# A change to a kernel

A Trainium2 kernel in raw Bass. Each change is traced through the code before it is run; then its result is given, and at the end why.

## The inputs

From the reference program:

~~~python
kernel_name = 'mk_metaformer_d1_conv_nchw256_r2_3d605d'
~~~

The reference program's inputs, by name, type and shape:

~~~text
x: float32 [16, 128, 32, 32]
L0_conv_m1_Win: float32 [2048, 1024]
L0_conv_m1_convw: float32 [1024, 1, 4]
L0_conv_m1_convb: float32 [1024]
L0_conv_m1_Wx: float32 [68, 1024]
L0_conv_m1_Wdt: float32 [1024, 64]
L0_conv_m1_bdt: float32 [1024]
L0_conv_m1_Alog: float32 [1024, 2]
L0_conv_m1_D: float32 [1024]
L0_conv_m1_Wout: float32 [1024, 1024]
L0_conv_m2_Win: float32 [2048, 1024]
L0_conv_m2_convw: float32 [1024, 1, 4]
L0_conv_m2_convb: float32 [1024]
L0_conv_m2_Wx: float32 [68, 1024]
L0_conv_m2_Wdt: float32 [1024, 64]
L0_conv_m2_bdt: float32 [1024]
L0_conv_m2_Alog: float32 [1024, 2]
L0_conv_m2_D: float32 [1024]
L0_conv_m2_Wout: float32 [1024, 1024]
L0_conv_ln1_g: float32 [1024]
L0_conv_ln1_b: float32 [1024]
L0_conv_ln2_g: float32 [1024]
L0_conv_ln2_b: float32 [1024]
L0_conv_W_mid: float32 [128, 128]
L0_conv_W_spa: float32 [1024, 1024]
L0_conv_b_spa: float32 [1024]
L0_conv_W_res: float32 [128, 128]
L0_ffn_W_gat: float32 [128, 16]
L0_ffn_att_src: float32 [4, 4]
L0_ffn_att_dst: float32 [4, 4]
L0_ffn_b_gat: float32 [16]
L0_ffn_ln_gamma: float32 [16]
L0_ffn_ln_beta: float32 [16]
L0_ffn_W1: float32 [4, 128, 256]
L0_ffn_b1: float32 [4, 256]
L0_ffn_W2: float32 [4, 256, 128]
L0_ffn_b2: float32 [4, 128]
L0_ffn_edge_index: int32 [2, 524288]
~~~

## The kernel

This version passes the check below. Parts that the changes do not touch are left out, as marked.

~~~python
from contextlib import ExitStack
import concourse.bass as bass
from concourse import mybir
ALU = mybir.AluOpType
ACT = mybir.ActivationFunctionType
AX = mybir.AxisListType
F32 = mybir.dt.float32
BF16 = mybir.dt.bfloat16
I32 = mybir.dt.int32
P = 128
LOG_P = 7
B, C, S = 16, 128, 1024
# ... lines 13 to 21 left out
NE = 524288
BINS = M // P
HEADS, EXP = 4, 4
# ... lines 25 to 33 left out
LAST_KEY = 0x60000000
KEY_LAST = 14
# ... lines 36 to 38 left out
FR = 64
LOG_FR = 6
LOG_2FR = 7
FD = 48
# ... lines 43 to 48 left out
SUMS = HEADS * (EXP + 1)
OUTS = SUMS + HEADS
class Chain:
    def __init__(self, eng, sem, base=0):
        self.eng, self.sem, self.base, self.n = eng, sem, base, 0
    def mark(self, ins):
        self.n += 1
        ins.then_inc(self.sem, 1)
        return self.n
    def wait(self, mark):
        self.eng.wait_ge(self.sem, self.base + mark)
    def __call__(self, ins, wait_apart=None):
        self.n += 1
        ins.then_inc(self.sem, 1)
        if wait_apart:
            wait_apart(self.eng, (self.sem, self.base + self.n))
        else:
            self.eng.wait_ge(self.sem, self.base + self.n)
    def end(self, per):
        assert self.n == per, (self.n, per)
def sort_plan():
    plan = []
    for k in range(1, LOG_E + 1):
        if k >= LOG_F:
            plan.append((FLIP, LOG_F - 1, k - LOG_F))
        if k > LOG_F:
            plan.append((TURN, LOG_F - 1, 0))
            plan += [(UP, LOG_F - 1, b) for b in range(k - LOG_F - 1, -1, -1)]
            plan += [(UP, LOG_F - 1 if b < LOG_F - 1 else b - 1, b) for b in range(LOG_F - 1, LOG_P - 1, -1)]
            plan.append((TURN, LOG_F - 1, 0))
        for b in range((LOG_P if k > LOG_F else k) - 1, -1, -1):
# ... lines 80 to 97 left out
PRE_TICKS = (2,) * 4 + (4, 5) * 6
EARLY_TICKS = (4,) * 15
TICKS = 3
PACKETS = 7
# ... lines 102 to 108 stand in the diff
AHEAD = 8
RES = 8
CH = QW // P
def image_end(n):
    return KC * (n // 4) + OUT_AT + (KC * (n % 4) + KC - 1) // UNITS
def sort_places(plan):
    stages, groups = {}, {}
    tick, turn, last = 0, 0, None
# ... lines 117 to 121 left out
    for n, (kind, _, _) in enumerate(plan):
        if kind == TURN:
            t, q = last
            first = PACKETS * (t + 1) + TURN_LAG[min(q, TICKS - 1)]
            for g in range(KF // QW):
                groups[divmod(first + g, PACKETS)] = (turn, g)
            turn += 1
# ... lines 129 to 140 left out
def program(nc, a, stop=99):
# ... lines 142 to 144 left out
    def sem(name):
        return ctx.enter_context(nc.semaphore(name))
# ... lines 147 to 149 left out
    with ctx:
        stage = ctx.enter_context(ExitStack())
        def sb(name, shape, dt, where=None):
            return (where or ctx).enter_context(nc.sbuf_tensor(name, shape, dt))
        def ps(name, shape, dt, where=None):
            return (where or ctx).enter_context(nc.psum_tensor(name, shape, dt))
        sorted_d, first_d, len_d, sums_d, r_d, sz_d, xt_d, v_d, tab_d = (
            scr[k] for k in ("sorted", "first", "len", "sums", "r", "sz", "xt", "v", "tab"))
        s_passed = sem("s_passed")
        def wait_apart(eng, *waits):
            for sem_, n in waits:
                eng.wait_ge(sem_, n)
            eng.sem_inc(s_passed, 1)
        ident = sb("ident", [P, P], F32)
        eps5 = sb("eps5", [P, 1], F32)
        eps6 = sb("eps6", [P, 1], F32)
        places = sb("places", [P, 4], F32)
        row_pos, b_pos, end_at = (places[:, n:n + 1] for n in range(3))
# ... lines 168 to 173 stand in the diff
        tokens = tok_t[:].rearrange("p b n -> p (b n)")
        x2_d = scr["x2"]
        s_const = sem("s_const")
        x_in = a["x"].rearrange("b c h w -> b c (h w)")
        plan = sort_plan()
        stages, groups = sort_places(plan)
        turns = [n for n, step in enumerate(plan) if step[0] == TURN]
        done_at = [0]
        for kind, _, _ in plan:
            done_at.append(done_at[-1] + {UP: 4, BOTH: 4, FLIP: 2, TURN: 0}[kind])
        def keys_in(n):
            return sum(1 for kind, _, _ in plan[:n] if kind != FLIP) % 2
        def half_done(n, half):
            kind, s, _ = plan[n - 1]
            return done_at[n - 1] + (done_at[n] - done_at[n - 1]) // 2 * (half + 1) if s == LOG_F - 1 else done_at[n]
        with ExitStack() as st, nc.Block() as block:
            w = [{k: a[f"m{m}_{k}"] for k in ("WinT", "convw", "convb", "WxT", "WdtT", "bdt", "Alog", "D", "WoutT")}
# ... lines 191 to 220 left out
            part_i = sb("part_i", [P, 1], I32, st)
            gray_i = sb("gray_i", [P, 1], I32, st)
            bit_i = sb("bit_i", [P, 8], I32, st)
# ... lines 224 to 226 left out
            row_i = sb("row_i", [P, 3], I32, st)
# ... lines 228 to 242 left out
            raw = [act[:, 2].rearrange("p k n -> p (k n)").bitcast(I32),
                   xT[:, 1].rearrange("p k n -> p (k n)").bitcast(I32)]
# ... lines 245 to 327 left out
            firsts_at = {(e, (1, 2, 4, 2)[n % 4]): n for n, e in enumerate(ends)}
            roots_at = {(e + (n % 4 == 2), (1, 2, 0, 2)[n % 4]): n for n, e in enumerate(ends)}
            seconds_at = {(e + (n % 4 > 0), (3, 0, 2, 0)[n % 4]): n for n, e in enumerate(ends)}
            mids_at = {(e + 1 + (n % 4 == 2), (3, 6, 3, 6)[n % 4]): n for n, e in enumerate(ends[:B])}
            outs_at = {e + 1 + (n % 4 == 2): n for n, e in enumerate(ends)}
            rests_at = {e - (n % 4 != 2): n for n, e in enumerate(ends) if n >= B}
# ... lines 334 to 338 left out
            pad = spare[0:1, 4 * P:5 * P].bitcast(I32)
# ... lines 340 to 353 left out
            def _(sp):
# ... lines 355 to 378 left out
                def load_ln(m):
                    for to, name in ((ln_g, "g"), (ln_b, "b")):
                        sp.dma_start(to, a[f"ln{m + 1}_{name}"].rearrange("(o n) -> o n", o=1).partition_broadcast(P)
# ... lines 382 to 389 left out
                def store_rows(b):
                    if 0 <= b < B:
                        sp.wait_ge(s_row, b + 1)
                        with nc.allow_non_contiguous_dma(reason="a row of the table to a node"):
# ... lines 394 to 442 left out
                for t in range(STEPS):
# ... lines 444 to 496 left out
                    if t == SEARCH - 1:
# ... lines 498 to 500 left out
                        sp.dma_start(sorted_d[0:NE, :].rearrange("(p c) o -> p (c o)", p=P),
                                     last_keys.bitcast(I32)).then_inc(s_stored, 16)
                        sp.wait_ge(s_const, 3)
                        for n in range(PADS):
                            sp.dma_start(sorted_d[NE + n * P:NE + (n + 1) * P, :].rearrange("(o c) x -> o (c x)", o=1),
# ... lines 506 to 520 left out
                    if t == TOK_AT - 2:
# ... lines 522 to 526 left out
                        for n, name in enumerate(("att_src", "att_dst")):
# ... lines 528 to 534 left out
            def _(g):
# ... lines 536 to 540 left out
                g.iota(part_i[:], pattern=[[0, 1]], base=0, channel_multiplier=1)
                g.wait_ge(s_const, 1)
                g.affine_select(out=ident[:], in_=ident[:], compare_op=ALU.not_equal, fill=1.0, base=0,
                                pattern=[[-1, P]], channel_multiplier=1).then_inc(s_const, 1)
# ... lines 545 to 548 left out
                for x in range(3):
                    if x == 2:
                        g.wait_ge(s_rowi, 2)
                    g.indirect_dma_start(row_of[x].bitcast(I32), None,
                                         sorted_d[0:NE, :].rearrange("(r c) o -> r (c o)", c=KF),
# ... lines 554 to 583 left out
            def _(t_):
                def turn(place):
                    if place in groups:
                        n, g = groups[place]
                        old = keys[keys_in(turns[n])]
                        t_.wait_ge(s_cmp, half_done(turns[n], g // (GB // 2)))
                        t_.wait_ge(s_tev, n * GB + g)
                        for k in range(QW // P):
                            last = t_.transpose(turn_ps[:, k * P:(k + 1) * P],
                                                old[:, g * QW + k * P:g * QW + (k + 1) * P], ident[:])
# ... lines 594 to 700 left out
                for t in range(STEPS):
# ... lines 702 to 708 left out
                    turn((t, 0))
# ... lines 710 to 713 left out
                    turn((t, 1))
# ... lines 715 to 721 left out
                    turn((t, 2))
# ... lines 723 to 729 left out
                    turn((t, 3))
                    if t < NJ:
                        in_part(t, 1, 0)
                    turn((t, 4))
                    if t < NJ:
                        in_part(t, 1, 1)
                    turn((t, 5))
# ... lines 737 to 745 left out
                    turn((t, 6))
            @block.scalar
            def _(s_):
                def turned(place):
                    if place in groups:
                        n, g = groups[place]
                        new = keys[1 - keys_in(turns[n])]
# ... lines 753 to 755 left out
                        s_.activation(new[:, g * QW:(g + 1) * QW], turn_ps[:], ACT.Copy).then_inc(s_tev, 1)
# ... lines 757 to 802 left out
                def decay(j):
                    x, m, jj = j % 2, layer(j // KC), j % KC
                    s_.wait_ge(s_dt, j + 1)
                    for i, d in enumerate((dec0, dec1)):
# ... lines 807 to 935 left out
            def _(v):
                ck = Chain(v, s_ck)
                kc, ks, kl, kb, kt = (Chain(v, x) for x in (s_pck, s_cch, s_lch, s_bch, s_tch))
# ... lines 939 to 953 left out
                def compare(old, new, s, b, half, downward):
                    lo, hi = sides(old, s, b, half)
                    to_lo, to_hi = sides(new, s, b, half)
# ... lines 957 to 1036 left out
                def norm_second(n):
# ... lines 1038 to 1041 left out
                    v.tensor_scalar(sn, out_ps[:, 2 * (n % 2):2 * (n % 2) + 2].rearrange("p h n -> p (h n)"),
                                    mv[:, n % 2, 0:1], rstd[:, 0:1], ALU.subtract, ALU.mult).then_inc(s_ls, 1)
# ... lines 1044 to 1052 left out
                def rows_before(y):
                    ck(v.tensor_scalar(row_of[y], row_of[y], bounds[:, y:y + 1], None, ALU.is_lt))
# ... lines 1055 to 1084 left out
                ck(v.tensor_scalar(gray_i[:], part_i[:], 1, None, ALU.logical_shift_left))
                ck(v.tensor_tensor(gray_i[:], gray_i[:], part_i[:], ALU.bitwise_xor))
                for n in range(8):
                    op = v.tensor_scalar(bit_i[:, n:n + 1], gray_i[:], n, 1, ALU.logical_shift_right, ALU.bitwise_and)
                ck(op)
                v.tensor_scalar(sign[:], bit_i[:], -2.0, 1.0, ALU.mult, ALU.add)
                ck(v.tensor_scalar(bin_key[:, 0:1], part_i[:], LOG_P + KEY_DST, None, ALU.logical_shift_left))
                v.tensor_scalar(gray_i[:], part_i[:], 1.0, None, ALU.add)
                ck(v.tensor_scalar(bin_key[:, 0:1], bin_key[:, 0:1], KEY_BIAS, None, ALU.bitwise_or))
                for n, x in ((1, part_i), (2, gray_i)):
                    v.tensor_scalar(bin_key[:, n:n + 1], x[:], LOG_P + KEY_LAST, LAST_KEY, ALU.logical_shift_left,
                                    ALU.bitwise_or)
                ck(v.tensor_scalar(bin_key[:, 3:4], gray_i[:], LOG_P + KEY_DST, KEY_BIAS, ALU.logical_shift_left,
                                   ALU.bitwise_or))
# ... lines 1099 to 1101 left out
                first = keys[0][:]
                high = keys[1][:].bitcast(I32)
                v.wait_ge(s_edges, 32)
                ck(v.tensor_scalar(first, src_i, 0.0, float(M), ALU.is_lt, ALU.mult))
                v.tensor_scalar(high, dst_i, LOG_M, None, ALU.logical_shift_right)
                ck(v.tensor_tensor(first, src_i, first, ALU.add))
                v.tensor_scalar(dst_i, dst_i, M - 1, None, ALU.bitwise_and)
                ck(v.tensor_scalar(high, high, 1.0, None, ALU.min))
                ck(v.scalar_tensor_tensor(out=dst_i, in0=high, scalar=float(M), in1=dst_i, op0=ALU.mult, op1=ALU.max))
                v.scalar_tensor_tensor(out=high, in0=first, scalar=float(M - 1), in1=high, op0=ALU.is_ge, op1=ALU.max)
                ck(v.tensor_scalar(src_i, first, float(M - 1), 0.0, ALU.min, ALU.max))
                ck(v.tensor_scalar(first.bitcast(I32), dst_i, KEY_DST, KEY_BIAS | KEY_EDGE, ALU.logical_shift_left,
                                   ALU.bitwise_or))
                ck(v.tensor_tensor(first.bitcast(I32), first.bitcast(I32), src_i, ALU.bitwise_or))
                ck(v.tensor_scalar(dst_i, dst_i, KEY_LAST, LAST_KEY, ALU.logical_shift_left, ALU.bitwise_or))
                v.copy_predicated(first, high, dst_i.bitcast(F32)).then_inc(s_keys, 1)
# ... lines 1118 to 1126 left out
                for t in range(STEPS):
# ... lines 1128 to 1142 left out
                    if t == SEARCH:
                        v.wait_ge(s_first, 32)
                        for y in range(3):
                            op = v.tensor_scalar(before[:, y], firsts, bounds[:, y:y + 1], None, ALU.is_lt)
# ... lines 1147 to 1150 left out
                    if t == SEARCH + 2:
                        v.wait_ge(s_rows, 32)
                        rows_before(0)
                        v.sem_inc(s_rowi, 1)
                        rows_before(1)
                    if t == SEARCH + 3:
                        v.wait_ge(s_rows, 48)
                        rows_before(2)
                        ck(v.scalar_tensor_tensor(out=ends_f[:], in0=row_f[:], scalar=float(KF), in1=n_in[:],
                                                  op0=ALU.mult, op1=ALU.add))
                        v.sem_inc(s_len, 1)
                        v.tensor_copy(row_pos[:], ends_f[:, 0:1])
                        ck(v.tensor_copy(b_pos[:], ends_f[:, 1:2]))
                        v.tensor_copy(key_at[:], row_pos[:])
                        v.tensor_copy(b_at[:], b_pos[:])
                    if t == SEARCH + 6:
                        v.wait_ge(s_lend, 48)
# ... lines 1168 to 1174 stand in the diff
                            op = v.tensor_tensor(w_att[:, n].rearrange("p h e -> p (h e)"), w_row[:, 0:H16], att[:, n, :],
                                                 ALU.mult)
                        ck(op)
                        v.tensor_reduce(w_row[:, H16:ROW].rearrange("p (n h) -> p n h", n=2), w_att, AX.X,
                                        ALU.add).then_inc(s_wt, 1)
        ys = sb("ys", [P, SLOTS, EXP, QW], F32)
        y_d = scr["y"]
        n_last = sb("n_last", [P, BINS], F32)
        dst_n = sb("dst_n", [P, BINS, HEADS], F32)
        row_last = sb("row_last", [P, ROW], F32)
# ... lines 1185 to 1190 stand in the diff
        s_fall = sem("s_fall")
        s_fell = sem("s_fell")
        s_w = sem("s_w")
        s_packed = sem("s_packed")
# ... lines 1195 to 1214 left out
        found = tokens[:, at:at + BINS * OUTS].rearrange("p (n x) -> p n x", x=OUTS)
        at += BINS * OUTS
# ... lines 1217 to 1223 left out
        base = tokens[:, at:at + BINS * HEADS].rearrange("p (n h) -> p n h", h=HEADS)
        with ExitStack() as st, nc.Block() as block:
            F1 = FR + 1
            edge_k = sb("edge_k", [P, FR], I32, st)
            work = sb("work", [P, BINS // 8 * FR], F32, st)
            same = work[:].rearrange("p (n f) -> p n f", f=FR)
            merge_k = [work[:, n * WIDE:(n + 1) * WIDE] for n in range(2)]
            kept = work[:, 2 * WIDE:4 * WIDE].rearrange("p (x f) -> p x f", x=2)
            half_k = work[:, 4 * WIDE:5 * WIDE + 1].bitcast(I32)
            drop = work[:, 5 * WIDE + 1:6 * WIDE + 2]
            n_drop = merge_k[0]
            edge_f = work[:, 6 * WIDE + 2:6 * WIDE + 2 + FR]
            node_x = sb("node_x", [P, FR + 1], I32, st)
# ... lines 1237 to 1240 left out
            n_start_i = sb("n_start_i", [P, 2, 1], I32, st)
            rem = sb("rem", [P, 1], F32, st)
            rem_row = sb("rem_row", [1, P], F32, st)
            slots_f = sb("slots_f", [1, 1], F32, st)
            slots_i = sb("slots_i", [1, 1], I32, st)
# ... lines 1246 to 1250 left out
            bin_f = sb("bin_f", [P, 1], F32, st)
            node_i = sb("node_i", [P, FR], I32, st)
            loop_k = sb("loop_k", [P, FR], I32, st)
            edge_i = sb("edge_i", [P, FR], I32, st)
            n_edge = sb("n_edge", [P, 1], F32, st)
# ... lines 1256 to 1265 stand in the diff
            by_value = sb("by_value", [P, H16 + HEADS, FR], F32, st)
            hold0 = sb("hold0", [P, HEADS, F1], F32, st)
            hold1 = sb("hold1", [P, HEADS, F1], F32, st)
            a_dst = sb("a_dst", [P, HEADS, F1], F32, st)
            sink = sb("sink", [P, HEADS, F1], F32, st)
            logit = sb("logit", [P, HEADS, F1], F32, st)
# ... lines 1272 to 1277 stand in the diff
            run = sb("run", [P, OUTS, F1], F32, st)
            dist_f = sb("dist_f", [P, FR], F32, st)
            dist = sb("dist", [P, FR], I32, st)
            hop_ps = ps("hop_ps", [P, QW], I32, st)
            hop = hop_ps[:, 0:LOG_FR * FR].rearrange("p (b f) -> p b f", f=FR)
            b_mark = hop_ps[:, LOG_FR * FR:QW]
            one_f = sb("one_f", [P, WIDE], F32, st)
            hop_k = keep_ps[:, SUMS * F1:SUMS * F1 + WIDE].bitcast(I32)
            hop_n = keep_ps[:, SUMS * F1 + WIDE:SUMS * F1 + WIDE + LOG_2FR].bitcast(I32)
            of_last_n = got[:].rearrange("p y f x -> p (y f x)")[:, 0:BINS * H16]\
                .rearrange("p (n h e) -> p n h e", h=HEADS, e=EXP)
            sums = sb("sums", [P, 2, FR, OUTS], F32, st)
# ... lines 1290 to 1293 left out
            hid = sb("hid", [P, 2, FH, QW], F32, st)
            hid_ps = ps("hid_ps", [P, FH, QW], F32, st)
            y_ps = ps("y_ps", [P, 2, QW], F32, st)
            add_r = add[:].rearrange("p h e f -> p (h e) f")
# ... lines 1298 to 1305 stand in the diff
                sp.dma_start(w2[:], a["W2"].rearrange("e (f p) d -> p e f d", p=P)).then_inc(s_mw, 16)
                with nc.allow_non_contiguous_dma(reason="small parameters, one to a partition"):
                    sp.dma_start(b1[:], a["b1"].rearrange("e (f p) -> p e f", p=P)).then_inc(s_mw, 16)
                sp.dma_start(b2[:], a["b2"].rearrange("(o e) d -> o e d", o=1)).then_inc(s_mw, 16)
# ... lines 1310 to 1328 left out
                for used in first_sems:
                    sp.sem_clear(used)
            @block.tensor
            def _(t):
# ... lines 1333 to 1358 left out
            def _(g):
                g.iota(back[:], pattern=[[-1, FR]], base=FR - 1, channel_multiplier=0,
                       allow_small_or_imprecise_dtypes=True)
                g.iota(bin_f[:], pattern=[[0, 1]], base=0, channel_multiplier=P,
                       allow_small_or_imprecise_dtypes=True)
                g.iota(lo_cap[:], pattern=[[0, 1]], base=P, channel_multiplier=P,
                       allow_small_or_imprecise_dtypes=True)
                g.iota(sum_cap[:], pattern=[[0, 1]], base=TR - FR, channel_multiplier=TR,
                       allow_small_or_imprecise_dtypes=True).then_inc(s_gc, 1)
                def load_keys():
# ... lines 1369 to 1378 stand in the diff
                        g.indirect_dma_start(got[:, y, t, :], None, tab_d[:, :],
                                             bass.IndirectOffsetOnAxis(ap=src_at[:, y, t:t + 1], axis=0))\
                            .then_inc(s_got[y], 16)
                def append(y):
                    g.indirect_dma_start(sums_d[:, :], bass.IndirectOffsetOnAxis(ap=out_at[:, y, 0:1], axis=0),
                                         sums[:, y].rearrange("p f x -> p (f x)"), None).then_inc(s_app, 16)
                load_keys()
                load_first_last()
                g.iota(b_node[:], pattern=[[1, BINS]], base=0, channel_multiplier=BINS)
                g.memset(n_last[:], 0.0)
                g.memset(hold0[:], 0.0)
                g.memset(a_dst[:], 0.0)
                g.memset(sink[:], -BIG)
                g.memset(peak[:], 0.0)
                g.memset(logit[:], 0.0)
# ... lines 1394 to 1415 stand in the diff
                    pair(False)
                g.wait_ge(s_block, 1)
                append(1)
                wait_apart(g, (s_app, 32 * n + 32 * PAIRS + 16))
# ... lines 1420 to 1426 stand in the diff
                    v.memset(drop[:, 0:1], 0.0)
                    ck(v.tensor_scalar(node_i[:], back[:], next_lo[:, 0:1], lo_cap[:, 0:1], ALU.add, ALU.min))
                    v.tensor_scalar(node_x[:, 0:1], next_lo[:], float((KEY_BIAS >> KEY_DST) - 1), None, ALU.add)
                    ck(v.tensor_scalar(loop_k[:], node_i[:], KEY_DST, KEY_BIAS, ALU.logical_shift_left,
                                       ALU.bitwise_or))
                    cap = bin_key[:, 3:4].bitcast(F32)
                    for to, op in ((merge_k[0][:, 0:FR], ALU.min), (merge_k[0][:, FR:WIDE], ALU.max)):
                        last = v.scalar_tensor_tensor(out=to, in0=edge_k[:].bitcast(F32), scalar=cap,
                                                      in1=loop_k[:].bitcast(F32), op0=ALU.min, op1=op)
                    ck(last)
                    for n, b in enumerate(range(LOG_FR - 1, -1, -1)):
                        old = merge_k[n % 2][:].rearrange("p (m b r) -> p m b r", b=2, r=1 << b)
                        new = (merge_k[(n + 1) % 2][:] if b else kept[:, 0]).rearrange("p (m b r) -> p m b r", b=2, r=1 << b)
                        v.tensor_tensor(new[:, :, 0], old[:, :, 0], old[:, :, 1], ALU.min)
                        ck(v.tensor_tensor(new[:, :, 1], old[:, :, 0], old[:, :, 1], ALU.max))
                    merged = kept[:, 0].bitcast(I32)
                    odd, next_one = (merge_k[n][:].bitcast(I32) for n in range(2))
                    ck(v.tensor_scalar(half_k[:, 0:WIDE], merged, KEY_LAST, None, ALU.logical_shift_right))
                    v.tensor_scalar(odd, half_k[:, 0:WIDE], 1, None, ALU.bitwise_and)
                    ck(v.scalar_tensor_tensor(out=next_one, in0=half_k[:, 0:WIDE], scalar=1.0, in1=half_k[:, 1:WIDE + 1],
                                              op0=ALU.add, op1=ALU.is_equal))
                    ck(v.tensor_tensor(drop[:, 1:WIDE + 1], next_one, odd, ALU.is_gt))
                    ck(v.tensor_tensor_scan(n_drop[:], one_f[:], drop[:, 0:WIDE], 0.0, ALU.mult, ALU.add))
                    kept_i = kept[:].bitcast(I32)
                    ck(v.tensor_copy(kept_i[:, 1], n_drop[:]))
                    for b in range(LOG_FR):
                        d = 1 << b
                        ck(v.tensor_scalar(hop_k, kept_i[:, 1], b, 1, ALU.logical_shift_right, ALU.bitwise_and), wait_apart)
                        ck(v.copy_predicated(kept[:, :, 0:WIDE - d], hop_k[:, d:WIDE].unsqueeze(1)
                                             .to_broadcast([P, 2, WIDE - d]), kept[:, :, d:WIDE]))
                    merged = kept_i[:, 0, 0:FR]
                    v.tensor_scalar(src_at[:, y], merged, M - 1, None, ALU.bitwise_and)
                    v.tensor_scalar(node_x[:, 1:FR + 1], merged, KEY_DST, None, ALU.logical_shift_right)
                    ck(v.tensor_scalar(edge_i[:], merged, LOG_M, 1, ALU.logical_shift_right, ALU.bitwise_and))
                    if width < FR:
                        v.memset(starts[:, y, width:FR], 0.0)
                    v.tensor_tensor(starts[:, y, 0:width], node_x[:, 1:width + 1], node_x[:, 0:width], ALU.subtract)
                    ck(v.tensor_copy(edge_f[:], edge_i[:]))
                    v.tensor_scalar(dummy[:, y], edge_f[:], BIG, -BIG, ALU.mult, ALU.add)
                    v.tensor_reduce(n_start[:], starts[:, y, 0:width], AX.X, ALU.add)
                    ck(v.tensor_reduce(n_edge[:], edge_f[:, 0:width], AX.X, ALU.add))
                    v.tensor_copy(n_start_i[:, y], n_start[:])
# ... lines 1469 to 1477 stand in the diff
                    key = keys.bitcast(F32).unsqueeze(1).to_broadcast([P, part, FR])
                    for n in range(0, BINS, part):
                        mark = b_mark[:, n:n + part].bitcast(F32).unsqueeze(2).to_broadcast([P, part, FR])
# ... lines 1481 to 1486 stand in the diff
                    row = by_value[:]
                    start = starts[:, y]
                    v.tensor_scalar(hold0[:, :, 1:F1], spread(start, HEADS), -1.0, 1.0, ALU.mult, ALU.add)
                    ck(v.tensor_scalar(follows[:], start, -1.0, 1.0, ALU.mult, ALU.add))
                    v.tensor_scalar(sink[:, :, 1:F1], spread(start, HEADS), -BIG, None, ALU.mult)
                    ck(v.tensor_tensor_scan(dist_f[:], one_f[:, 0:FR], follows[:], 0.0, ALU.mult, ALU.add))
                    ck(v.tensor_tensor(dist[:], dist_f[:], start, ALU.mult))
                    for b in range(LOG_FR):
                        d = 1 << b
                        ck(v.tensor_scalar(hop[:, b], dist[:], b, 1, ALU.logical_shift_right, ALU.bitwise_and), wait_apart)
                        if b + 1 < LOG_FR:
                            ck(v.copy_predicated(dist[:, 0:FR - d], hop[:, b, d:FR], dist[:, d:FR]))
                    old = first_n[:, :, 0:FR]
                    for b in range(LOG_FR - 1, -1, -1):
                        d = 1 << b
                        new = (under, fall)[b % 2][:]
                        ck(v.tensor_copy(new, old), wait_apart)
                        ck(v.copy_predicated(new[:, :, d:FR], hop[:, b, d:FR].unsqueeze(1).to_broadcast([P, HEADS, FR - d]),
                                             old[:, :, 0:FR - d]))
                        old = new
                    for b in range(LOG_2FR):
                        last = v.tensor_scalar(hop_n[:, b:b + 1], n_start_i[:, y], b, 1, ALU.logical_shift_right,
                                               ALU.bitwise_and)
                    ck(v.tensor_tensor(hold1[:, :, 1:F1], old, spread(start, HEADS), ALU.mult))
                    ck(v.tensor_tensor(hold1[:, :, 1:F1], hold1[:, :, 1:F1], spread(dummy[:, y], HEADS), ALU.add))
                    ck(v.tensor_tensor_scan(flat(a_dst), flat(hold0), flat(hold1), 0.0, ALU.mult, ALU.add), wait_apart)
                    for b in range(LOG_2FR):
                        d = 1 << b
                        ck(v.copy_predicated(first_n[:, :, 0:WINDOW - d], hop_n[:, b:b + 1].unsqueeze(2)
                                             .to_broadcast([P, HEADS, WINDOW - d]), first_n[:, :, d:WINDOW]), wait_apart)
                    v.wait_ge(s_turned, 1)
                    v.sem_clear(s_turned)
                    ck(v.tensor_tensor(logit[:, :, 1:F1], row[:, H16:H16 + HEADS], a_dst[:, :, 1:F1], ALU.add))
                    ck(v.scalar_tensor_tensor(out=logit[:, :, 1:F1], in0=logit[:, :, 1:F1], scalar=0.2,
                                              in1=logit[:, :, 1:F1], op0=ALU.mult, op1=ALU.max))
                    ck(v.tensor_tensor_scan(flat(peak), flat(sink), flat(logit), 0.0, ALU.add, ALU.max))
                    v.tensor_tensor(under[:], logit[:, :, 1:F1], peak[:, :, 1:F1], ALU.subtract).then_inc(s_under, 1)
                    ck(v.tensor_tensor(fall[:], peak[:, :, 0:FR], peak[:, :, 1:F1], ALU.subtract))
                    v.scalar_tensor_tensor(out=fall[:], in0=fall[:], scalar=0.0, in1=sink[:, :, 1:F1], op0=ALU.min,
                                           op1=ALU.add).then_inc(s_fall, 1)
                    v.wait_ge(s_w, 1)
                    v.sem_clear(s_w)
                    ck(v.tensor_tensor(add[:, :, 0:EXP, 1:F1], row[:, 0:H16].rearrange("p (h e) f -> p h e f", e=EXP),
                                    add[:, :, EXP:EXP + 1, 1:F1].to_broadcast([P, HEADS, EXP, FR]), ALU.mult))
                    v.wait_ge(s_fell, 1)
                    v.sem_clear(s_fell)
                    v.wait_ge(s_free, 1)
                    v.sem_clear(s_free)
                    v.tensor_copy(run[:, SUMS:OUTS, 0:FR], peak[:, :, 0:FR])
                    ck(v.tensor_tensor_scan(run[:, 0:SUMS].rearrange("p x f -> p (x f)"), keep_r.rearrange("p x f -> p (x f)"),
                                            add_r.rearrange("p x f -> p (x f)"), 0.0, ALU.mult, ALU.add),
                       wait_apart)
                    for b in range(LOG_FR):
                        d = 1 << b
                        ck(v.copy_predicated(run[:, :, 0:FR - d], hop[:, b, d:FR].unsqueeze(1)
                                             .to_broadcast([P, OUTS, FR - d]), run[:, :, d:FR]), wait_apart)
                    ck(v.tensor_scalar(out_at[:, y], lo_at[:, y], bin_f[:, 0:1], sum_cap[:, 0:1], ALU.add, ALU.min))
                    v.sem_inc(s_packed, 1)
                    v.tensor_copy(logit[:, :, 0:1], peak[:, :, n:n + 1])
                    v.tensor_copy(add_r[:, :, 0:1], run[:, 0:SUMS, n:n + 1])
                    ck(v.tensor_copy(hold1[:, :, 0:1], a_dst[:, :, n:n + 1]))
                v.memset(keep_ps[:], 0.0)
                v.memset(one_f[:], 1.0)
                v.wait_ge(s_gc, 1)
# ... lines 1551 to 1569 stand in the diff
                    ck(v.tensor_scalar(slots_i[:], slots_i[:], THIRD, None, ALU.mult))
                    ck(v.tensor_scalar(rounds_i[:], slots_i[:], 16, None, ALU.logical_shift_right))
                    v.sem_inc(s_count, 1)
                def own_and_last(ck):
# ... lines 1574 to 1577 left out
                    v.tensor_scalar(base, n_last[:].unsqueeze(2).to_broadcast(nodes), 0.0, -BIG, ALU.is_equal, ALU.mult)
# ... lines 1579 to 1582 left out
                    ck(v.tensor_tensor(two[:, 1], two[:, 1], base, ALU.add))
                    ck(v.tensor_tensor(base, two[:, 0], two[:, 1], ALU.max))
                    ck(v.tensor_tensor(two, two, base.unsqueeze(1).to_broadcast([P, 2, BINS, HEADS]), ALU.subtract))
                    v.sem_inc(s_pre, 1)
# ... lines 1587 to 1589 left out
                    ck(v.tensor_tensor(two[:, 1], two[:, 1], n_last[:].unsqueeze(2).to_broadcast(nodes), ALU.mult))
                    v.tensor_tensor(more[:, :, :, EXP:EXP + 1].rearrange("p n h o -> p n (h o)"), two[:, 0], two[:, 1], ALU.add)
                    ck(v.tensor_tensor(of_last_n, of_last[:].unsqueeze(1).to_broadcast(four),
                                       two[:, 1].unsqueeze(3).to_broadcast(four), ALU.mult))
                    ck(v.tensor_tensor(more[:, :, :, 0:EXP], more[:, :, :, 0:EXP], of_last_n, ALU.add))
                def pair(r, first):
                    ck = Chain(v, s_mch)
# ... lines 1597 to 1616 stand in the diff
                    pair(2 * i, True)
                v.wait_ge(s_count, 1)
                with v.Fori(0, rounds(v)) as i:
                    pair(2 * i + 2 * PAIRS, False)
                own_and_last(Chain(v, s_mch))
            @block.scalar
            def _(s):
# ... lines 1624 to 1641 left out
                def pair(i, work=(), got_before=0):
                    for y in range(2):
                        mine = list(work[y]) if work else []
                        wait_apart(s, (s_got[y], 16 * FR * i + 16 * FR if work else 16 * FD * i + got_before))
                        s.activation(by_value[:], got[:, y, :, 0:H16 + HEADS].rearrange("p f x -> p x f"), ACT.Copy).then_inc(s_turned, 1)
                        for n in mine[0:1]:
                            expert(n)
                        s.wait_ge(s_under, 1)
                        s.sem_clear(s_under)
                        s.activation(add[:, :, EXP, 1:F1], under[:], ACT.Exp).then_inc(s_w, 1)
                        s.wait_ge(s_fall, 1)
                        s.sem_clear(s_fall)
                        s.activation(keep[:, :, :, 1:F1], fall[:].unsqueeze(2).to_broadcast([P, HEADS, EXP + 1, FR]),
                                     ACT.Exp).then_inc(s_fell, 1)
                        for n in mine[1:3]:
                            expert(n)
                        s.wait_ge(s_packed, 1)
                        s.sem_clear(s_packed)
                        wait_apart(s, (s_app, 16 * (2 * i + y) + 16))
                        s.activation(sums[:, y], run[:, :, 0:FR].rearrange("p x f -> p f x"),
                                     ACT.Copy).then_inc(s_copied, 1)
                        s.wait_ge(s_copied, 1)
                        s.sem_clear(s_copied)
                        s.sem_inc(s_block, 1)
                        s.sem_inc(s_free, 1)
                        for n in mine[3:]:
                            expert(n)
                share = [NQ_ALL * EXP * r // (2 * PAIRS) for r in range(2 * PAIRS + 1)]
                for i in range(PAIRS):
                    pair(i, [range(share[r], share[r + 1]) for r in (2 * i, 2 * i + 1)])
                outcome(NQ_ALL * EXP - 1)
                s.wait_ge(s_count, 1)
                with s.Fori(0, rounds(s)) as i:
                    pair(i + PAIRS, (), 16 * FR * PAIRS + 16 * FD - 16 * FD * PAIRS)
# ... lines 1676 to 1694 left out
        with ExitStack() as st, nc.Block() as block:
# ... lines 1696 to 1707 left out
            top = found[:, :, SUMS:OUTS]
# ... lines 1709 to 1732 left out
            def _(sp):
                for i, name in enumerate(("b_gat", "ln_gamma", "ln_beta")):
# ... lines 1735 to 1760 left out
            def _(t):
# ... lines 1762 to 1778 left out
            def _(s):
# ... lines 1780 to 1804 left out
            def _(v):
                ck = Chain(v, s_nch)
# ... lines 1807 to 1811 left out
                for i in range(EXP):
                    v.memset(rank[:, :, i:i + 1], float(EXP - 1 - i))
# ... lines 1814 to 1818 left out
                ck(v.tensor_tensor(many[:], base, top, ALU.max))
                v.tensor_tensor(below[:, 0], top, many[:], ALU.subtract)
                v.tensor_tensor(below[:, 1], base, many[:], ALU.subtract).then_inc(s_lead, 1)
# ... lines 1822 to 1834 left out
                v.tensor_tensor(agg_f, agg_f, spread(vec[0][:], H16), ALU.subtract).then_inc(s_cent, 1)
# ... lines 1836 to 1839 left out
                v.sem_inc(s_nv, 1)
# ... lines 1841 to 1848 left out
                ck(v.tensor_tensor(e_score[:], score[:], spread(vec[0][:], EXP), ALU.subtract))
                v.sem_inc(s_nv, 1)
                for d in range(1, EXP):
                    ck(v.tensor_tensor(beats[:, :, 0:EXP - d], score[:, :, 0:EXP - d], score[:, :, d:EXP], ALU.is_ge))
                    ck(v.tensor_tensor(rank[:, :, d:EXP], rank[:, :, d:EXP], beats[:, :, 0:EXP - d], ALU.add))
                    ck(v.tensor_tensor(rank[:, :, 0:EXP - d], rank[:, :, 0:EXP - d], beats[:, :, 0:EXP - d], ALU.subtract))
                v.wait_ge(s_na, 2)
                ck(v.scalar_tensor_tensor(out=gates[:], in0=rank[:], scalar=2.0, in1=e_score[:], op0=ALU.is_lt,
# ... lines 1857 to 1893 left out
SCRATCH = (("sorted", (NE + PADS * P, 1), I32), ("first", (P, 1), F32), ("len", (3, P), F32),
           ("sums", (P * TR, OUTS), F32), ("r", (B, C, S), F32), ("sz", (NJ, P, QW), F32), ("xt", (NI, P, KC, QW), F32),
# ... lines 1896 to 1928 left out
~~~

## The check

Each version is built for the chip and then run in the instruction-level simulator with its race detector on. The run must end, and the outputs must be finite and agree with the reference within bounds. A version can fail by a data race, a semaphore race, a deadlock, NaN or inf, wrong values, a read of memory that it has not written, or a refusal by the build. The simulator fills memory that was never written with NaN and refuses most reads of bytes that still belong to an earlier tile. The race detector takes semaphore waits and drains, with what follows from them, as order. Queue order serves between TensorE's matmuls and transposes, except in the row-tile case below; on another engine it does not order a compute instruction's write after an earlier compute instruction's read, whatever the distance. It also counts as data races, when nothing orders them, two engines on one PSUM bank and 32-partition quadrant, reads included; two matmuls from different row tiles of one tiling mode into one bank and quadrant; and two Pool instructions in which different Q7 cores both read or both write the same 16 partitions, the cores being counted from each operand's start partition. A wait on an engine's compute instruction covers its earlier compute instructions. Most reads of SBUF or PSUM bytes last written under another tensor's name are refused, padding included.

## Change 1, to the kernel above

~~~diff
--- before.py
+++ after.py
@@ -102,7 +102,10 @@
 TURN_LAG = (0, 2, 4)
 WIN, WOUT = 3, 4
 PAIRS = 8
-FIRST_LAST = (2 * PAIRS + 1) * FR
+FIRST_LAST = 1152
+LOG_LIST = 11
+NODE_AT = 22
+NO_NODE = 1 << 30
 PADS = -(-FIRST_LAST // P)
 NQ_ALL = B * S // QW
 SLOTS = 7
@@ -168,6 +171,7 @@
         b_over = places[0:1, 3:4]
         bin_key = sb("bin_key", [P, 4], I32)
         rounds_i = sb("rounds_i", [1, 1], I32)
+        lists_i = sb("lists_i", [1, 1], I32)
         key_at = sb("key_at", [P, 1], I32)
         b_at = sb("b_at", [P, 1], I32)
         tok_t = sb("tokens", [P, B, S], F32)
@@ -1168,7 +1172,9 @@
                         ends = len_row.rearrange("x o p -> x (o p)")
                         ck(v.tensor_tensor(len_f, ends[:, 2 * P:3 * P], ends[:, P:2 * P], ALU.subtract))
                         ck(v.tensor_reduce(b_over[:], len_f, AX.X, ALU.max))
-                        ck(v.tensor_scalar(b_over[:], b_over[:], float(-FIRST_LAST), None, ALU.add))
+                        ck(v.tensor_scalar(b_over[:], b_over[:], float(FR - 1 - FIRST_LAST), float(FR), ALU.add, ALU.max))
+                        ck(v.tensor_copy(lists_i[:], b_over[:]))
+                        ck(v.tensor_scalar(lists_i[:], lists_i[:], LOG_FR, None, ALU.logical_shift_right))
                         v.sem_inc(s_rnd, 1)
                         v.wait_ge(s_tw, 48)
                         for n in range(2):
@@ -1185,6 +1191,8 @@
         s_gc = sem("s_gc")
         s_key = sem("s_key")
         s_last = sem("s_last")
+        s_more = sem("s_more")
+        s_list = sem("s_list")
         s_idx = sem("s_idx")
         s_got = [sem("s_got0"), sem("s_got1")]
         s_mch = sem("s_mch")
@@ -1256,10 +1264,12 @@
             next_lo = sb("next_lo", [P, 1], F32, st)
             lo_at = sb("lo_at", [P, 2, 1], F32, st)
             out_at = sb("out_at", [P, 2, 1], I32, st)
-            b_first = sb("b_first", [P, FIRST_LAST], I32, st)
-            b_k = sb("b_k", [P, 2, FR], I32, st)
+            b_first = sb("b_first", [P, FIRST_LAST + 1], I32, st)
+            b_k = sb("b_k", [P, FR], I32, st)
+            place_f = sb("place_f", [P, BINS], F32, st)
+            list_at = sb("list_at", [P, 1], F32, st)
+            n_nodes = sb("n_nodes", [P, 1], F32, st)
             b_node = sb("b_node", [P, BINS], I32, st)
-            n_same = sb("n_same", [P, BINS], F32, st)
             src_at = sb("src_at", [P, 2, FR], I32, st)
             follows = sb("follows", [P, FR], F32, st)
             got = sb("got", [P, 2, FR, ROW], F32, st)
@@ -1272,6 +1282,7 @@
             peak = sb("peak", [P, HEADS, F1], F32, st)
             fall = sb("fall", [P, HEADS, FR], F32, st)
             under = sb("under", [P, HEADS, FR], F32, st)
+            n_same = under[:].rearrange("p h f -> p (h f)")[:, 0:BINS]
             keep_ps = ps("keep_ps", [P, 3 * QW], F32, st)
             keep = keep_ps[:, 0:SUMS * F1].rearrange("p (h e f) -> p h e f", h=HEADS, e=EXP + 1)
             add = sb("add", [P, HEADS, EXP + 1, F1], F32, st)
@@ -1298,8 +1309,13 @@
             keep_r = keep.rearrange("p h e f -> p (h e) f")
             def flat(x):
                 return x[:].rearrange("p h f -> p (h f)")
+            list_w = run[:].rearrange("p x f -> p (x f)")[:, 0:FIRST_LAST].bitcast(I32)
+            list_f = sums[:, 0].rearrange("p f x -> p (f x)")[:, 0:FIRST_LAST + 1]
+            list_i = list_f.bitcast(I32)
             def rounds(eng):
                 return eng.value_load(rounds_i[0:1, 0:1], min_val=1, max_val=(NE + P + 2 * FD) // (2 * FD))
+            def lists(eng):
+                return eng.value_load(lists_i[0:1, 0:1], min_val=1, max_val=NE // FR)
             @block.sync
             def _(sp):
                 sp.dma_start(w1[:], a["W1"].rearrange("e d f -> d e f")).then_inc(s_mw, 16)
@@ -1369,10 +1385,10 @@
                     g.indirect_dma_start(edge_k[:], None, sorted_d[:, :],
                                          bass.IndirectOffsetOnAxis(ap=key_at[:, 0:1], axis=0)).then_inc(s_key, 16)
                 def load_first_last():
-                    g.indirect_dma_start(b_first[:], None, sorted_d[:, :],
+                    g.indirect_dma_start(b_first[:, 0:FIRST_LAST], None, sorted_d[:, :],
                                          bass.IndirectOffsetOnAxis(ap=b_at[:, 0:1], axis=0)).then_inc(s_last, 16)
-                def load_last(y):
-                    g.indirect_dma_start(b_k[:, y], None, sorted_d[:, :],
+                def load_last():
+                    g.indirect_dma_start(b_k[:], None, sorted_d[:, :],
                                          bass.IndirectOffsetOnAxis(ap=b_at[:, 0:1], axis=0)).then_inc(s_last, 16)
                 def gather(y, n):
                     for t in range(n):
@@ -1394,22 +1410,30 @@
                 g.memset(add[:], 0.0)
                 g.memset(hold1[:], 0.0)
                 g.memset(run[:], 0.0)
+                g.iota(list_w, pattern=[[1 << LOG_LIST, FIRST_LAST]], base=1 << LOG_LIST, channel_multiplier=0)
+                g.iota(place_f[:], pattern=[[1, BINS]], base=0, channel_multiplier=0,
+                       allow_small_or_imprecise_dtypes=True)
                 g.memset(sums[:, 1], 0.0).then_inc(s_block, 1)
                 g.memset(sums[:, 0], 0.0).then_inc(s_gc, 1)
                 g.sem_inc(s_free, 1)
-                def pair(first):
+                def more_lists():
+                    with g.Fori(0, lists(g)):
+                        g.wait_ge(s_more, 1)
+                        g.sem_clear(s_more)
+                        load_last()
+                def pair(first, begin=False):
                     for y in range(2):
                         g.wait_ge(s_idx, 1)
                         g.sem_clear(s_idx)
                         load_keys()
-                        if not first:
-                            load_last(1 - y)
                         gather(y, FR if first else FD)
+                        if begin and not y:
+                            more_lists()
                         g.wait_ge(s_block, 1)
                         g.sem_clear(s_block)
                         append(1 - y)
-                for _ in range(PAIRS):
-                    pair(True)
+                for i in range(PAIRS):
+                    pair(True, i == 0)
                 g.wait_ge(s_count, 1)
                 n = rounds(g)
                 with g.Fori(0, n):
@@ -1420,7 +1444,7 @@
                 g.sem_inc(s_appended, 1)
             @block.vector
             def _(v):
-                def merge(ck, r, y, last_on, width):
+                def merge(ck, r, y, width):
                     v.wait_ge(s_key, 16 * r + 16)
                     v.tensor_copy(lo_at[:, y], next_lo[:])
                     v.memset(half_k[:, WIDE:WIDE + 1], 0)
@@ -1469,9 +1493,6 @@
                     v.tensor_tensor(next_lo[:], next_lo[:], n_start[:], ALU.add)
                     ck(v.tensor_tensor(row_pos[:], row_pos[:], n_edge[:], ALU.add))
                     ck(v.tensor_copy(key_at[:], row_pos[:]))
-                    if last_on:
-                        ck(v.tensor_scalar(b_pos[:], b_pos[:], float(last_on), float(NE), ALU.add, ALU.min))
-                        ck(v.tensor_copy(b_at[:], b_pos[:]))
                     v.sem_inc(s_idx, 1)
                 def count(ck, keys):
                     part = BINS // 8
@@ -1481,6 +1502,63 @@
                         ck(v.tensor_tensor(same[:], key, mark, ALU.is_equal))
                         ck(v.tensor_reduce(n_same[:, n:n + part], same[:], AX.X, ALU.add))
                     ck(v.tensor_tensor(n_last[:], n_last[:], n_same[:], ALU.add))
+                def count_first(ck):
+                    n_all = FIRST_LAST
+                    node, bit, node_f, far_f, here, gone = (work[:, n * BINS:(n + 1) * BINS] for n in range(6))
+                    word = [work[:, n * BINS:(n + 1) * BINS].bitcast(I32) for n in (6, 7)]
+                    bit, far = bit.bitcast(I32), node.bitcast(I32)
+                    gone = gone.bitcast(I32)
+                    v.tensor_scalar(list_at[:], bin_f[:], float(LAST_KEY >> KEY_LAST), None, ALU.add)
+                    v.memset(gone, NO_NODE)
+                    ck(v.tensor_scalar(b_first[:, 0:n_all], b_first[:, 0:n_all], KEY_LAST, None, ALU.logical_shift_right))
+                    v.memset(b_first[:, n_all:n_all + 1], BINS)
+                    v.memset(list_f[:, 0:1], 0.0)
+                    ck(v.tensor_scalar(b_first[:, 0:n_all], b_first[:, 0:n_all], list_at[:, 0:1], float(BINS), ALU.subtract,
+                                       ALU.min))
+                    ck(v.tensor_tensor(list_f[:, 1:n_all + 1], b_first[:, 1:n_all + 1], b_first[:, 0:n_all], ALU.is_equal))
+                    v.tensor_scalar(b_first[:, 0:n_all], b_first[:, 0:n_all], NODE_AT, None, ALU.logical_shift_left)
+                    ck(v.tensor_tensor_scan(list_f[:, 0:n_all], list_f[:, 0:n_all], list_f[:, 0:n_all], 0.0, ALU.add, ALU.max))
+                    v.tensor_tensor(n_nodes[:], list_f[:, n_all - 1:n_all], list_f[:, n_all:n_all + 1], ALU.add)
+                    ck(v.tensor_tensor(list_w, list_w, list_f[:, 0:n_all], ALU.add))
+                    v.tensor_scalar(n_nodes[:], n_nodes[:], -1.0, float(n_all), ALU.mult, ALU.add)
+                    ck(v.tensor_tensor(list_w, list_w, b_first[:, 0:n_all], ALU.bitwise_or))
+                    for b in range(LOG_LIST):
+                        d = 1 << b
+                        if d < n_all:
+                            ck(v.tensor_scalar(list_i[:, 0:n_all], list_w, b, 1, ALU.logical_shift_right, ALU.bitwise_and))
+                            ck(v.copy_predicated(list_w[:, 0:n_all - d], list_i[:, d:n_all], list_w[:, d:n_all]), wait_apart)
+                    v.tensor_scalar(here, place_f[:], n_nodes[:, 0:1], None, ALU.is_lt)
+                    ck(v.tensor_scalar(far, list_w[:, 0:BINS], NODE_AT, None, ALU.logical_shift_right))
+                    ck(v.tensor_tensor(far_f, far, place_f[:], ALU.subtract))
+                    ck(v.tensor_tensor(far, far_f, here, ALU.mult))
+                    v.tensor_scalar(bit, here, -1.0, 1.0, ALU.mult, ALU.add)
+                    ck(v.tensor_scalar(word[0], list_w[:, 0:BINS], NO_NODE - (1 << LOG_LIST), None, ALU.bitwise_and))
+                    ck(v.tensor_tensor(word[0], word[0], far, ALU.bitwise_or))
+                    ck(v.copy_predicated(word[0], bit, gone), wait_apart)
+                    for n, b in enumerate(range(LOG_P - 1, -1, -1)):
+                        d = 1 << b
+                        old, new = word[n % 2], word[(n + 1) % 2]
+                        v.tensor_copy(new, old)
+                        ck(v.tensor_scalar(bit, old, b, 1, ALU.logical_shift_right, ALU.bitwise_and))
+                        ck(v.copy_predicated(new, bit, gone), wait_apart)
+                        ck(v.copy_predicated(new[:, d:BINS], bit[:, 0:BINS - d], old[:, 0:BINS - d]), wait_apart)
+                    last = word[LOG_P % 2]
+                    v.tensor_scalar(far, last, NODE_AT, None, ALU.logical_shift_right)
+                    ck(v.tensor_scalar(bit, last, LOG_LIST, (1 << LOG_LIST) - 1, ALU.logical_shift_right, ALU.bitwise_and))
+                    ck(v.tensor_tensor(here, far, place_f[:], ALU.is_equal))
+                    ck(v.tensor_tensor(node_f, here, bit, ALU.mult))
+                    ck(v.tensor_tensor_scan(far_f, node_f, node_f, 0.0, ALU.max, ALU.max))
+                    v.tensor_copy(n_last[:, 0:1], far_f[:, 0:1])
+                    ck(v.tensor_tensor(n_last[:, 1:BINS], far_f[:, 1:BINS], far_f[:, 0:BINS - 1], ALU.subtract))
+                def count_more():
+                    with v.Fori(0, lists(v)) as i:
+                        ck = Chain(v, s_list)
+                        ck(v.tensor_scalar(b_pos[:], b_pos[:], float(FR), float(NE), ALU.add, ALU.min))
+                        ck(v.tensor_copy(b_at[:], b_pos[:]))
+                        v.sem_inc(s_more, 1)
+                        v.wait_ge(s_last, 16 * i + 32)
+                        count(ck, b_k[:])
+                        v.sem_clear(s_list)
                 def spread(x, n):
                     return x.unsqueeze(1).to_broadcast([P, n, FR])
                 def compute(ck, y, n):
@@ -1551,19 +1629,17 @@
                 ck = Chain(v, s_mch)
                 v.tensor_copy(out_at[:, 1], sum_cap[:])
                 ck(v.tensor_copy(next_lo[:], bin_f[:]))
-                merge(ck, 0, 0, 0, FR)
+                merge(ck, 0, 0, FR)
                 v.wait_ge(s_mw, 96)
                 v.memset(first_n[:, :, P:WINDOW], 0.0)
                 ck(v.tensor_copy(first_n[:, :, 0:P].rearrange("p h n -> p n h"), dst_n[:]))
-                v.wait_ge(s_last, 16)
                 v.wait_ge(s_gc, 2)
                 ck(v.tensor_scalar(b_mark, b_node[:], KEY_LAST, LAST_KEY, ALU.logical_shift_left, ALU.bitwise_or))
-                count(ck, b_first[:, 0:FR])
+                ck(v.tensor_scalar(b_pos[:], b_pos[:], float(FIRST_LAST - FR), None, ALU.add))
                 v.sem_clear(s_mch)
                 def loop_rounds(ck):
                     v.wait_ge(s_remd, 32)
                     ck(v.tensor_reduce(slots_f[:], rem_row[:], AX.X, ALU.max))
-                    ck(v.tensor_tensor(slots_f[:], slots_f[:], b_over[:], ALU.max))
                     ck(v.tensor_scalar(slots_f[:], slots_f[:], float(2 * FD), float(2 * FD), ALU.add, ALU.max))
                     ck(v.tensor_copy(slots_i[:], slots_f[:]))
                     ck(v.tensor_scalar(slots_i[:], slots_i[:], LOG_GROUP, None, ALU.logical_shift_right))
@@ -1597,20 +1673,21 @@
                     for y in range(2):
                         if first:
                             turn = r + y + 1 == 2 * PAIRS
-                            merge(ck, r + y + 1, 1 - y, FIRST_LAST if turn else 0, FD if turn else FR)
+                            merge(ck, r + y + 1, 1 - y, FD if turn else FR)
                             if r + y + 2 == 2 * PAIRS:
                                 ck(v.scalar_tensor_tensor(out=rem[:], in0=next_lo[:], scalar=-1.0, in1=lo_cap[:],
                                                           op0=ALU.mult, op1=ALU.add))
                                 ck(v.tensor_tensor(rem[:], rem[:], end_at[:], ALU.add))
                                 ck(v.tensor_tensor(rem[:], rem[:], row_pos[:], ALU.subtract))
                                 v.sem_inc(s_rem, 1)
-                            count(ck, b_first[:, (r + y + 1) * FR:(r + y + 2) * FR])
+                            if r + y == 0:
+                                v.wait_ge(s_last, 16)
+                                count_first(ck)
+                                count_more()
                             if turn:
                                 loop_rounds(ck)
                         else:
-                            v.wait_ge(s_last, 16 * (r + y + 1) - 16 * (2 * PAIRS - 1))
-                            merge(ck, r + y + 1, 1 - y, FR, FD)
-                            count(ck, b_k[:, 1 - y])
+                            merge(ck, r + y + 1, 1 - y, FD)
                         compute(ck, y, FR if first else FD)
                     v.sem_clear(s_mch)
                 for i in range(PAIRS):
~~~

### Trace

1. The hunks in order.
- Constants: `FIRST_LAST` goes from 17·64 = 1088 to 1152; `PADS` stays 9; `LOG_LIST`, `NODE_AT`, `NO_NODE` are new.
- `lists_i` [1,1] I32 is allocated and computed from `b_over`, which is now clamped.
- New semaphores `s_more`, `s_list`.
- `b_first` gains a column, `b_k` becomes [P, FR]; `place_f`, `list_at`, `n_nodes` are new; `n_same` becomes a view of `under`.
- `list_w` is a view of `run`; `list_f` and `list_i` are views of `sums[:, 0]`; `lists(eng)` loads the trip count.
- Pool: `load_last()` loses `y`, two iotas are added, `more_lists` runs after the first `gather`.
- Vector: `merge` loses `last_on`; `count_first` and `count_more` are added and run once at `r + y == 0`; `s_last` waits move; `b_over` leaves `loop_rounds`.

2. Shapes. `b_mark = hop_ps[:, 384:QW]` with a 512-column bank gives BINS = 128. `OUTS` = 24, `F1` = 65: `run` has 1560 columns ≥ 1152. `sums[:, 0]` has 64·24 = 1536 ≥ 1153. `work` has 16·64 = 1024 columns = 8·128, so `word[1]` ends at 1024. `under` has 256 ≥ 128. SBUF grows by 260 B (`b_first`) less 256 B (`b_k`) plus a few small tensors; `place_f` replaces `n_same`. All views fit.

3. Trip count. 524288 edges over 128 partitions; `len_f` is the length of each partition's last-node list. With a longest list under 1153+64, `max(len − 1089, 64) >> 6` = 1. For len = 1300: 211 >> 6 = 3, and 3·64 = 192 ≥ 148. `b_pos` gets +1088 then +64 per trip, so trip 0 reads from offset 1152. Does the `b_pos` update race the Pool's read? The DMA reads `b_at`, which is rewritten in `count_more` after `v.wait_ge(s_last, 16)`. Ordered.

4. Removed waits. `v.wait_ge(s_last, 16)` moved to just before `count_first`, the first reader of `b_first`. The wait in the non-first branch guarded `b_k`, which that branch no longer reads. `load_last(1 - y)` goes with its increments; the only waits on `s_last` printed are 16 and `16*i + 32`.

5. `s_more`, `s_list`, deadlock. Pool: waits `s_idx` (prologue `merge`), `load_keys()`, `gather(0, FR)`, then `more_lists`. Vector: `merge(ck, 1, 1, FR)` waits `s_key` ≥ 32, supplied by that `load_keys`, increments `s_idx`, then `count_first`, `count_more`, `v.sem_inc(s_more, 1)`. Pool waits `s_more`, clears, loads; `s_last` = 32. Vector passes, counts, then `compute(0)`. Pool then waits `s_block`, already 1 from the memset. No cycle. A second `s_more` increment follows `s_last` ≥ 32, whose DMA was issued after the clear. `s_idx`: the earlier clear precedes `load_keys`, on which the increment depends, as before. `s_list` is waited after each increment, then cleared. These close.

6. Pool neighbours of the new iota.
```
g.memset(run[:], 0.0)
g.iota(list_w, ...)
```
Both write `run[:, 0:1152]` with no wait between. Is that a race? Both operands start at partition 0, so the same Q7 core writes the same 16 partitions; the Trainium skill (GPSIMD Engine Reference) states that core k serves its own 16 partitions and begins the next instruction once its share is finished, the hazard being between different cores. The check's statement denies queue order for a write after a read; this is a write after a write, and whether the detector orders it is not stated outright. It stays an open risk, examined against a certain one below. `place_f` and `list_w` are covered for Vector by `s_gc` ≥ 2 on the last memset.

7. `sums[:, 0]` as scratch. Pool's first `append(1 - y)` reads `sums[:, 1]`. Scalar writes `sums[:, 0]` after `s_packed` from `compute(0)`, later than `count_first`'s chained ops. `append(0)` follows that copy. Closed. `run` is rewritten in `compute`: columns 0:SUMS by the scan, `run[:, SUMS:OUTS, 0:FR]` by copy; all after chain waits. `list_w` ends at 1152 < 1300, inside the scanned part.

8. `count_first`, neighbours on Vector.
- `work` is reused after `merge`; its last reads (`edge_f` reduce) are `ck`-waited.
- `list_at`, `gone`: covered by the next `ck`.
- `v.memset(b_first[:, n_all:n_all+1], BINS)` and `list_f[:, 0:1]`: covered by the next `ck`, disjoint bytes.
- The shift by `NODE_AT` follows the waited `is_equal`; the scan's `ck` covers it.
- `n_nodes` add reads `list_f` after the scan; covered by the next `ck`; the second `n_nodes` op comes after that wait.
- Compaction loop: each op waited.
- `here` written, then `ck(far)`; `far_f`; `far` rewritten after the waited read. `bit` and `word[0]` fine.
- Expansion loop: `tensor_copy(new, old)` follows a waited instruction; `bit` is rewritten after the waited predicated copies. `LOG_P % 2` = 1: after 7 trips, n = 6 writes `word[1]`. Matches.
- Tail: `n_last[:, 0:1]` and `[:, 1:]` disjoint. Pool's `n_last` memset is covered by `s_gc`.
No Vector race appears.

9. Values of `list_w`. Iota gives (j+1)·2048, at most 1152·2048 = 2359296 < 2^22 and < 2^24, so the fp32 add of the drop count is exact. Node ≤ 128 shifted by 22 is ≤ 2^29, below `NO_NODE`. `list_at` = 128p + (0x60000000 >> 14) = 128p + 98304; key >> 14 minus it is the local node, clamped to 128.

10. The scan. `list_f[j]` (j ≥ 1) = `b[j] == b[j-1]`, meaning position j−1 is dropped; `list_f[0]` = 0. The needed value is the running sum. The written line:
```
tensor_tensor_scan(list_f, list_f, list_f, 0.0, ALU.add, ALU.max)
```
The kernel's own use, `scan(peak, sink, logit, 0.0, add, max)`, is state = max(state + in0, in1). Here state = max(state + f, f) = state + f. This is the running sum: flags 0,1,0,1 give 0,1,1,2. Correct. `n_nodes` = 1152 − total drops.

11. Compaction and expansion. List nodes 2,2,5,128…: drops before = 0,1,1,1,2…. Dropped position 0 has count 0 and stays; position 1 (count 1, end 2) moves to 0; position 2 to 1. Could a dropped element overwrite a kept one? A dropped element shares its count with the previous kept neighbour's successor rule and targets the slot of the following kept element; it is the scheme of `merge`, where counts are monotone and the later element overwrites. Stale copies keep a bit already handled. Expansion: `far` = node − place, MSB first, vacated slots set to `gone`. The sentinel 128 at place 0 has `far` = 128, bit 7, never moves, and 128 ≠ 0 gives `here` = 0. At place k ≥ 1 it would move to 128 and falls off. The mask keeps bits 11–29. Max-scan and difference give counts: node 2 → 2, node 5 → 1. The indices close.

12. `count_more`. `n_same` lives in `under`, written before first read; Scalar reads `under` only after `s_under`. Extra keys of later partitions match no `b_mark`. `value_load` of `lists_i` crosses a block boundary like `rounds_i`'s writer does not; the block-end ordering is not printed. Mixed I32/F32 operands in arithmetic ops appear with non-bitwise ALU ops only; bitwise ops are all I32.

13. Weighing. Values, semaphores and Vector ordering close. The remaining access is the Pool pair `g.memset(run[:], 0.0)` then `g.iota(list_w, ...)`: two writes of the same bytes with no semaphore or drain between. The check grants queue order only to TensorE and counts only waits and drains as order, though its Pool clause concerns different cores and its explicit denial concerns writes after reads. The same core writes both, in order, which favours acceptance; `v.wait_ge(s_gc, 2)` closes the later reads. A pass is forecast, with a data race there as the likeliest failure.

Verdict before the run: it passes the check (chance of passing: 62 in 100).

### Result

The version failed with a data race.

~~~text
RaceCondition: Single-core race (core 0)
WRITE(run) without proper synchronization with prior op WRITE(run) which is Pool instruction #92, but this WRITE is only synchronized with Pool instructions through #76.
Prior Instruction I-15253 :  PL Memset out=[dt.float32@run_set:[[1560, 128], [1, 1560]]] mode=Const constant=0 
Current Instruction I-15254 :  PL Iota out=[dt.int32@run_set:[[1560, 128], [1, 1152]]] pattern=[[2048, 1152]] base=2048 channel_multiplier=0 
~~~

## Trying a fix

Step 6 found this pair: Pool instruction #92 is `g.memset(run[:], 0.0)` over 1560 columns; the added `list_w` iota rewrites its first 1152 while synchronized only through #76. The repair must make the writes disjoint or put a wait or an explicit drain between them; disjoint ranges need no semaphore.

~~~diff
--- before.py
+++ after.py
@@ -1410,5 +1410,5 @@
                 g.memset(add[:], 0.0)
                 g.memset(hold1[:], 0.0)
-                g.memset(run[:], 0.0)
+                g.memset(run[:].rearrange("p x f -> p (x f)")[:, FIRST_LAST:OUTS * F1], 0.0)
                 g.iota(list_w, pattern=[[1 << LOG_LIST, FIRST_LAST]], base=1 << LOG_LIST, channel_multiplier=0)
                 g.iota(place_f[:], pattern=[[1, BINS]], base=0, channel_multiplier=0,
~~~

The memset now covers columns 1152 to 1559 and the iota columns 0 to 1151, so no byte is written twice. The iota initializes the scratch, and the scan later rewrites columns 0 to 1299 before `run` is read there. `s_gc` at 2 still covers both writes, and no count or space changes. The remaining risk is a fault that the race hid: the in-place scan, the list arithmetic or the new loops. Chance of passing: 82 in 100.

The patched version passed the check.

The run confirms that disjoint ranges cure the race; the patched version was not run on a chip. No order is added, and no overlap or part of the change is given up; no printed line shows another such pair. The forecast's "before `run` is read there" is false: `count_first` reads the iota's values through `list_w` before the scan in `compute` rewrites them. Only the memset and the check's outcome were tested, not each hunk alone.

## Why change 1 failed

The rule comes from the check's statement and the message: semaphore waits and drains count as order, queue order serves between TensorE's matmuls and transposes, except in the row-tile case, and Pool queue order did not order this write after a write. Before the change no printed Pool instruction rewrote `run` after its memset, and Vector's writes followed `v.wait_ge(s_gc, 2)`.

On a chip both operands start at partition 0, so each core writes its own partitions twice. The Trainium skill (GPSIMD Engine Reference) documents stale data between different cores; harm here is unsettled and was not run.

The trace in hindsight. Step 6 found the pair and called it "an open risk"; step 13 named it the likeliest failure but still forecast a pass: "The same core writes both, in order, which favours acceptance". This assumed that the detector credits Pool queue order for a write after a write, although step 13 had itself stated that the check "counts only waits and drains as order". No wait or drain stands between the memset and the iota, so the pair is unordered on every schedule and a data race was the forecast to make. The different-core clause adds races; it exempts no same-core pair.

Other slips: step 6 promised comparison "against a certain one below", and none followed. Step 11's account of the sentinel is wrong, though harmless: `b_first[:, n_all]` is set to `BINS`, so every 128 at the end of the sorted list is dropped and left out of `n_nodes`; places from `n_nodes` on get `here` = 0 and `far` = 0 and are replaced by `gone` before the expansion loop. Step 12's sentence on `rounds_i` is garbled: `lists_i` is written in the earlier block, `rounds_i` in the same block as its load.

To carry over. When a change adds an initialising write through a new view of a buffer, compare its byte range with the earlier writes on the same engine that no wait or drain puts before it, adjacent or not. Two overlapping Pool writes with no wait or drain between them are a race for this check even when the same cores write both.
